# A change to a kernel

A Trainium2 kernel in raw Bass. Each change is traced through the code before it is run; then its result is given, and at the end why.

## The inputs

From the reference program:

~~~python
kernel_name = 'mk_gnn_resnorm_d1_gnn_r8_b59937'
_drawn_inputs = setup_inputs
def setup_inputs(seed: int=0):
    np.random.seed(seed)
    _w = jnp.asarray
    def _rec_inputs():
        import jax
        import jax.numpy as jnp
        _gk = jax.random.key(seed)
        x = 3.989e-05 + 0.1 * jax.random.normal(jax.random.fold_in(_gk, 1), (12500, 64), jnp.float32)
        _s = jax.random.randint(jax.random.fold_in(_gk, 2), (100000,), 0, 12500, jnp.int32)
        _d = jax.random.randint(jax.random.fold_in(_gk, 3), (100000,), 0, 12500, jnp.int32)
        _loop = jnp.arange(12500, dtype=jnp.int32)
        src = jnp.concatenate([_s, _d, _loop])
        dst = jnp.concatenate([_d, _s, _loop])
        _o = jnp.argsort(dst, stable=True)
        src = src[_o]
        dst = dst[_o]
        edge_type_64 = jax.random.randint(jax.random.fold_in(_gk, 12), (212500,), 0, 64, jnp.int32)
        return (x, src, dst, edge_type_64)
    x, src, dst, edge_type_64 = _rec_inputs()
    def _L0_gnn_setup():
        import jax, jax.numpy as jnp
        import numpy as np
        N_HOPS = 2
        NEG_SLOPE = 0.2
        def _hop(emb, head, tail, rel_e, W, N):
            a_input = jnp.concatenate([emb[head], emb[tail]], axis=-1)
            e = jnp.sum(a_input @ W * rel_e, axis=-1)
            e = jax.nn.leaky_relu(e, NEG_SLOPE)
            seg_max = jax.ops.segment_max(e, head, num_segments=N)
            ex = jnp.exp(e - seg_max[head])
            denom = jax.ops.segment_sum(ex, head, num_segments=N)
            alpha = ex / denom[head]
            agg = jax.ops.segment_sum(emb[tail] * alpha[:, None], head, num_segments=N)
            return agg + emb
        key = jax.random.key(seed)
        k1, k2, k3, k4, k5 = jax.random.split(key, 5)
        N, E, D, R = (12500, 200000, 64, 64)
        edge_index = jax.random.randint(k1, (2, E), 0, N, dtype=jnp.int64)
        edge_type = jax.random.randint(k2, (E,), 0, R, dtype=jnp.int64)
        entity_emb = jax.random.normal(k3, (N, D), dtype=jnp.float32) * 0.1
        relation_emb = jax.random.normal(k4, (R, D), dtype=jnp.float32) * 0.1
        W = jax.random.normal(k5, (2 * D, D), dtype=jnp.float32) * 0.1
        return {'edge_index': edge_index, 'edge_type': edge_type, 'entity_emb': entity_emb, 'relation_emb': relation_emb, 'W': W}
    _L0_gnn_all = _L0_gnn_setup()
    _L0_gnn_in = {k: v for k, v in _L0_gnn_all.items() if k in ('relation_emb', 'W')}
    del _L0_gnn_all
    return {'x': x, 'src': src, 'dst': dst, 'edge_type_64': edge_type_64, 'L0_gnn_relation_emb': _L0_gnn_in['relation_emb'], 'L0_gnn_W': _L0_gnn_in['W']}
def setup_inputs(seed=0):
    import zlib
    import numpy as np
    out = dict(_drawn_inputs(seed))
    spreads = {}
    factors = {'L0_gnn_relation_emb': 4.163, 'L0_gnn_W': 4.238}
    for name, (base, spread) in spreads.items():
        noise = np.random.default_rng([zlib.crc32(name.encode()), seed]).standard_normal(out[name].shape)
        drawn = base * np.exp(spread * noise) if base else spread * noise
        out[name] = jnp.asarray(drawn.astype(out[name].dtype))
    for name, factor in factors.items():
        out[name] = (out[name] * factor).astype(out[name].dtype)
    return out
~~~

## The kernel

This version passes the check below. Parts that the changes do not touch are left out, as marked.

~~~python
import concourse.bass as bass
from concourse import mybir
from contextlib import ExitStack
def gnn_kernel(nc, x, src, dst, etype, rel, W, out):
    f32, i32, bf16 = mybir.dt.float32, mybir.dt.int32, mybir.dt.bfloat16
    ALU, ACT, AX = mybir.AluOpType, mybir.ActivationFunctionType, mybir.AxisListType
    L = 128
    N, D = x.shape
    E = src.shape[0]
    T = rel.shape[0]
    HOPS = 2
    NB = -(-(N + 1) // L)
    NP = NB * L
    COLS = -(-E // (L * 64)) * 64
# ... lines 15 to 19 left out
    V = D + 1
    S = V + 1
    RW = D + T + 3
# ... lines 23 to 28 left out
    ctx = ExitStack()
    with ctx:
        def sem(name):
            return ctx.enter_context(nc.semaphore(name))
        def sb(scope, name, shape, dt=f32):
            return scope.enter_context(nc.sbuf_tensor(name, shape, dt))
        def pb(scope, name, shape, dt=f32):
            return scope.enter_context(nc.psum_tensor(name, shape, dt))
        def reached(step, k):
            return not isinstance(step, int) or step >= k
        class Chain:
            def __init__(self, eng, s, start=0, turn=None):
                self.eng, self.sem, self.n, self.base, self.turn = eng, s, start, 0, turn
            def __call__(self, ins):
                ins.then_inc(self.sem, 1)
                self.n += 1
                self.eng.wait_ge(self.sem, self.base + self.n)
                if self.turn is not None:
                    self.eng.sem_inc(self.turn, 1)
        def rounds(eng, chain, n, links, body, peel=1):
            for i in range(peel):
                body(i)
            before = chain.n
            with eng.Fori(peel, n) as i:
                chain.base = (i - peel) * links
                body(i)
                assert chain.n == before + links, chain.n - before
            chain.n, chain.base = before + (n - peel) * links, 0
# ... lines 57 to 63 stand in the diff
        pbase = sb(ctx, "pbase", [L, 1])
        base = sb(ctx, "base", [L, NB])
        cnt = sb(ctx, "cnt", [L, NB])
        startix = sb(ctx, "startix", [L, NB], i32)
        endix = sb(ctx, "endix", [L, NB], i32)
        has = sb(ctx, "has", [L, NB])
        emb = sb(ctx, "emb", [L, NB, D])
        wqp = sb(ctx, "wqp", [D, 2 * T])
        psc_sem, pcar, hf_ok, six_ok = sem("p_scattered"), sem("p_carried"), sem("hf_ok"), sem("six_ok")
        pcarry = sb(ctx, "pcarry", [L, T])
# ... lines 74 to 80 stand in the diff
        hfirst = sb(ctx, "hfirst", [L, 1], i32)
        cutT = sb(ctx, "cutT", [S, L])
        res = sb(ctx, "res", [L, NB, D])
        dve_links, act_links, pe_links, pool_links = (sem(n) for n in ("dve_links", "act_links", "pe_links", "pool_links"))
        turns, pe_turns = sem("pool_turns"), sem("pe_turns")
        chain_at = {"dve": 0, "act": 0, "pool": 0}
        def one_hot(table, digits, width, q, r):
            return nc.vector.tensor_tensor(
                table[:, r, :, :, :], iota2[:, 0:width, :].unsqueeze(1).to_broadcast([L, 2, width, 2]),
                digits[:, bass.ds(4 * q, 4)].rearrange("p (a c) -> p a c", c=2).unsqueeze(2).to_broadcast([L, 2, width, 2]),
                ALU.is_equal)
        tables = ExitStack()
        ps = sb(tables, "ps0", [L, NB, T])
# ... lines 94 to 100 left out
        before = sb(early, "before", [1, RW])
# ... lines 102 to 109 left out
        x_zero = sem("x_zero")
        tqw, node_T, node_e, node_m, node_q = (sem(n) for n in ("tqw", "node_T", "node_e", "node_m", "node_q"))
        hloads, loads, const, wqp_ok = (sem(n) for n in ("hloads", "loads", "const", "wqp_ok"))
        with ExitStack() as s0:
            raw = sb(s0, "raw", [L, 3, KB, L], i32)
            rawf = sb(s0, "rawf", [L, 3, KB, L])
# ... lines 116 to 122 stand in the diff
            pads, rawf_ok, tr_ok, ev_ok, w_tr, w_ev, win_tr, win_ev, lim_ok, lim_tr = (sem(n) for n in (
                "pads", "rawf_ok", "tr_ok", "ev_ok", "w_tr", "w_ev", "win_tr", "win_ev", "lim_ok", "lim_tr"))
            GT = KB // 4 + 1
            full = (KB - 1) * L * L
# ... lines 127 to 129 left out
            WC = COLS // 4
            block = s0.enter_context(nc.Block())
            @block.sync
            def _(sp):
# ... lines 134 to 144 left out
                sp.dma_start(w1[0:T, 2, :], rel).then_inc(loads, 16)
# ... lines 146 to 150 left out
            def _(gp):
# ... lines 152 to 157 left out
                gp.wait_ge(pads, 6)
                nc.gpsimd.affine_select(out=ident[:, :], in_=onesf[:, :], pattern=[[-1, L]], compare_op=ALU.is_equal,
                                        fill=0.0, base=0, channel_multiplier=1).then_inc(const, 1)
                nc.gpsimd.affine_select(out=trif[:, :], in_=onesf[:, :], pattern=[[1, L]], compare_op=ALU.is_gt,
# ... lines 162 to 168 stand in the diff
                nc.gpsimd.iota(pcol[:, :], pattern=[[0, 1]], base=0, channel_multiplier=1,
                               allow_small_or_imprecise_dtypes=True).then_inc(const, 1)
            @block.tensor
            def _(pe):
                pe.wait_ge(const, 6)
                for n, k in enumerate((2, 0, 1)):
                    pe.wait_ge(rawf_ok, n + 1)
                    for g in range(GT):
# ... lines 177 to 179 left out
                        for t in range(4 * g, min(4 * g + 4, KB)):
                            last = nc.tensor.transpose(psA[m % 4][:, (t % 4) * L:(t % 4 + 1) * L], rawf[:, k, t, :], ident[:, :])
                        last.then_inc(tr_ok, 1)
                pe.wait_ge(loads, 16 * n_loads)
                for k in range(3):
                    last = nc.tensor.transpose(psw[0:D, k * D:(k + 1) * D], w1[:, k, :], ident[0:D, 0:D])
                last.then_inc(w_tr, 1)
                pe.wait_ge(w_ev, 1)
                nc.tensor.matmul(psw[0:D, 0:T], wT[:, 0, :], wT[:, 2, :], start=True, stop=True)
                nc.tensor.matmul(psw[0:D, T:2 * T], wT[:, 1, :], wT[:, 2, :], start=True, stop=True).then_inc(w_tr, 1)
# ... lines 190 to 196 left out
            def _(act):
# ... lines 198 to 205 left out
                nc.scalar.copy(wqp[:, :], psw[0:D, 0:2 * T]).then_inc(wqp_ok, 1)
            @block.vector
            def _(dve):
# ... lines 209 to 223 left out
                for k in range(4):
                    dve.wait_ge(win_tr, k + 1)
                    last = nc.vector.tensor_scalar(t0b[:, k * WC // 4:(k + 1) * WC // 4], psA[k][:, 0:WC // 4], float(NP - L), None, ALU.min)
# ... lines 227 to 234 left out
                nc.vector.tensor_tensor(lim[:, 4:5], lim[:, 2:3], lim[:, 3:4], ALU.mult).then_inc(lim_ok, 1)
# ... lines 236 to 242 left out
        with ExitStack() as s1:
# ... lines 244 to 252 left out
            z_ok, oh_ok, h_used, cnt_ok, pre_ok, stg_ok = (sem(n) for n in ("z_ok", "oh_ok", "h_used", "cnt_ok", "pre_ok", "stg_ok"))
# ... lines 254 to 256 left out
            def _(sp):
                sp.wait_ge(z_ok, 1)
                with sp.Fori(0, ZR) as i:
                    sp.dma_start(xz[:, bass.ds(i * 16 * T, 16 * T)], zeros[:, :]).then_inc(x_zero, 16)
# ... lines 261 to 263 left out
                sp.dma_start(tq[:, D:D + T].rearrange("(b p) d -> p b d", p=L), qs[:, :, :]).then_inc(tqw, 16)
                sp.wait_ge(tqw, 48)
            @block.tensor
            def _(pe):
                def body(i, nodes=False):
                    for u in range(8):
                        q = 8 * i + u
                        pe.wait_ge(oh_ok, q + 1)
                        for c in range(4):
                            last = nc.tensor.matmul(psc[:, 0:NB], pairl[:, u % 4, c // 2, :, c % 2], pairb[:, u % 4, c // 2, :, c % 2],
                                                    start=isinstance(i, int) and i == 0 and u == 0 and c == 0,
                                                    stop=isinstance(i, int) and i == HR - 1 and u == 7 and c == 3)
                        last.then_inc(h_used, 1)
                        if nodes and u == 2:
                            pe.wait_ge(stg_ok, i)
                            pe.sem_inc(pe_turns, 1)
                            nc.tensor.transpose(psE[:, 0, :], stage[:, 0, :], ident[:, :])
                            nc.tensor.transpose(psE[:, 1, :], stage[:, 1, :], ident[:, :]).then_inc(node_T, 1)
                        if nodes and u == 5:
                            pe.wait_ge(node_e, i)
                            nc.tensor.matmul(psQ[:, 0, :], eT[:, 0, :], wqp[:, :], start=True, stop=True)
                            nc.tensor.matmul(psQ[:, 1, :], eT[:, 1, :], wqp[:, :], start=True, stop=True).then_inc(node_m, 1)
# ... lines 286 to 294 left out
            def _(act):
                with act.Fori(1, NB // 2 + 1) as i:
                    b = 2 * i - 2
                    nc.scalar.copy(stage[:, :, :], emb[:, bass.ds(b, 2), :]).then_inc(stg_ok, 1)
# ... lines 299 to 302 left out
                    nc.scalar.copy(ps[:, bass.ds(b, 2), :], psQ[:, 0:2, T:2 * T]).then_inc(node_q, 1)
            @block.vector
            def _(dve):
                link = Chain(dve, dve_links, chain_at["dve"])
                nc.vector.memset(zeros[:, :], 0.0).then_inc(z_ok, 1)
                def body(i):
                    for u in range(8):
                        q = 8 * i + u
                        if reached(q, 4):
                            dve.wait_ge(h_used, q - 3)
                        one_hot(pairl, hl, L, q, u % 4)
                        one_hot(pairb, hb, NB, q, u % 4).then_inc(oh_ok, 1)
# ... lines 315 to 324 left out
        with ExitStack() as s3:
# ... lines 326 to 336 left out
            rankix = sb(s3, "rankix", [L, 4, 8], i32)
            tix = sb(s3, "tix", [L, 2, 16], i32)
            recst = sb(s3, "recst", [L, 4, 8, RW])
            psT = [pb(s3, f"psT{k}", [L, 2, 4, L], bf16) for k in range(2)]
            psU = pb(s3, "psU", [L, 2, 4, L], bf16)
            psS = pb(s3, "psS", [L, 4, L])
            psG = pb(s3, "psG", [L, 4, L])
            psH = pb(s3, "psH", [L, 4, L])
            psR = [pb(s3, f"psR{k}", [L, 4, D + T]) for k in range(2)]
            oh2, t_ok, h_ok, same_ok, g_ok, oT_ok, r_ok, s_ok, m_ok, grp_ok, tix_ok, rmm_ok, row_out, sp_turns, dve_turns = (sem(n) for n in (
                "oh2", "t_ok", "h_ok", "same_ok", "g_ok", "oT_ok", "r_ok", "s_ok", "m_ok", "grp_ok", "tix_ok", "rmm_ok", "row_out", "sp_turns", "dve_turns"))
            win_ok = [sem(f"win_ok{k}") for k in range(4)]
            scat = [sem(f"scat{k}") for k in range(4)]
            OUT = 8 * 16
            RR = Q4 // 8
            block = s3.enter_context(nc.Block())
            @block.sync
            def _(sp):
                def windows(i):
                    for u in range(8):
                        q = 8 * i + u
                        if reached(q, 4):
                            sp.wait_ge(rmm_ok, q - 3)
                            sp.sem_inc(sp_turns, 1)
                        t0 = sp.value_load(t0i[0:1, bass.ds(q, 1)], min_val=0, max_val=NP - L)
                        sp.dma_start(win[:, u % 4, 0, :], tq[bass.ds(t0, L), :]).then_inc(win_ok[u % 4], 16)
# ... lines 363 to 368 left out
                with sp.Else():
                    sp.sem_inc(sp_turns, 1)
            @block.gpsimd
            def _(gp):
                def rows_in(q, u):
                    if reached(q, 4):
                        gp.wait_ge(rmm_ok, q - 3)
                        gp.sem_inc(turns, 1)
# ... lines 377 to 381 left out
                def scatter(g, n):
                    gp.wait_ge(row_out, 2 * n + 2)
                    gp.sem_inc(turns, 1)
                    gp.wait_ge(grp_ok, n + 1)
                    gp.sem_inc(turns, 1)
# ... lines 387 to 390 left out
                def both(i):
                    for h in range(2):
                        gp.wait_ge(tix_ok, 2 * i + h + 1)
                        gp.sem_inc(turns, 1)
# ... lines 395 to 418 left out
            def _(dve):
                link = Chain(dve, dve_links, chain_at["dve"])
                def counts(q, u):
                    dve.wait_ge(h_ok, q + 1)
                    if reached(q, 1):
                        dve.wait_ge(r_ok, q)
                    nc.vector.tensor_tensor(ring_r[:, u % 4, :, :], psH[:, :, 0:NB],
                                            ring_r[:, (u - 1) % 4, 3:4, :].to_broadcast([L, 4, NB]), ALU.add).then_inc(r_ok, 1)
                def priors(q, u):
                    dve.wait_ge(same_ok, q + 1)
                    nc.vector.scalar_tensor_tensor(prior[:, u % 2, :, :], psS[:, :, :], 2.0,
                                                   trib[:, :].unsqueeze(1).to_broadcast([L, 4, L]),
                                                   ALU.is_equal, ALU.mult).then_inc(s_ok, 1)
                def ranks(q, u, i):
                    g, k = (u // 2) % 4, u % 2
                    if k == 0:
                        if reached(q, 8):
                            dve.wait_ge(scat[g], OUT * (i + u // 8))
                            dve.sem_inc(dve_turns, 1)
                        nc.vector.tensor_copy(recst[:, g, :, TAIL:RW], recc[:, :, bass.ds(4 * q, 8)].rearrange("p k c -> p c k"))
                    dve.wait_ge(g_ok, q + 1)
# ... lines 440 to 442 left out
                    nc.vector.tensor_reduce(rank[:, :], masked[:, :, :], AX.X, ALU.add).then_inc(m_ok, 1)
                    dve.wait_ge(m_ok, q + 1)
                    last = nc.vector.tensor_copy(rankix[:, g, 4 * k:4 * k + 4], rank[:, :])
                    if k == 1:
                        last.then_inc(grp_ok, 1)
                def body(i):
                    for u in range(8):
                        q = 8 * i + u
                        if u % 4 == 0:
                            if reached(q, 8):
                                dve.wait_ge(rmm_ok, q - 4)
                                dve.sem_inc(dve_turns, 1)
                            nc.vector.tensor_copy(tix[:, u // 4, :], recc[:, 0, bass.ds(4 * q, 16)]).then_inc(tix_ok, 1)
                        one_hot(pairl, hl, L, q, u % 4)
                        one_hot(pairb, hb, NB, q, u % 4)
                        one_hot(pairt, ub, L, q, u % 4).then_inc(oh2, 1)
                        if reached(q, 1):
                            counts(q - 1, u - 1)
                        if reached(q, 2):
                            priors(q - 2, u - 2)
                        if reached(q, 3):
                            ranks(q - 3, u - 3, i)
# ... lines 465 to 473 left out
            def _(pe):
                def pair(table, u, c):
                    return table[:, u % 4, c // 2, :, c % 2]
                def flip(q, u):
# ... lines 478 to 480 left out
                    for c in range(4):
                        nc.tensor.transpose(psT[u % 2][:, 0, c, :], pair(pairl, u, c), identb[:, :])
                        nc.tensor.transpose(psT[u % 2][0:NB, 1, c, :], pair(pairb, u, c), identb[:, :])
                        last = nc.tensor.transpose(psU[:, 0, c, :], pair(pairt, u, c), identb[:, :])
                    last.then_inc(t_ok, 1)
                def hist(q, u):
                    if reached(q, 1):
                        pe.wait_ge(r_ok, q)
                    for c in range(4):
                        for b in range(c + 1):
                            last = nc.tensor.matmul(psH[:, c, 0:NB], pair(pairl, u, b), pair(pairb, u, b), start=b == 0, stop=b == c)
                    last.then_inc(h_ok, 1)
                def same(q, u):
# ... lines 494 to 496 left out
                    for c in range(4):
                        nc.tensor.matmul(psS[:, c, :], oTb[:, u % 4, c, :], oTb[:, u % 4, c, :], start=True, stop=False)
                        last = nc.tensor.matmul(psS[:, c, :], oTc[:, u % 4, c, :], oTc[:, u % 4, c, :], start=False, stop=True)
                    last.then_inc(same_ok, 1)
                def rows_of(q, u, n, fit):
# ... lines 502 to 504 left out
                    for c in range(4):
                        last = nc.tensor.matmul(psR[u % 2][:, c, :], oTt[:, u % 4, c, :], win[:, u % 4, 0 if fit else c, :], start=True, stop=True)
                    last.then_inc(rmm_ok, 1)
                def candidates(q, u):
# ... lines 509 to 512 left out
                    for c in range(4):
                        r = ring_r[:, u % 4, c - 1, :] if c else ring_r[:, (u - 1) % 4, 3, :]
                        nc.tensor.matmul(psG[:, c, 0:NB], oTf[:, u % 4, c, :], r, start=True, stop=False)
                        last = nc.tensor.matmul(psG[:, c, 0:NB], prior[:, u % 2, c, :], pair(pairb, u, c), start=False, stop=True)
                    last.then_inc(g_ok, 1)
                def program(fit):
                    def body(i):
                        for u in range(8):
                            q = 8 * i + u
                            flip(q, u)
                            hist(q, u)
                            if reached(q, 1):
                                same(q - 1, u - 1)
                                rows_of(q - 1, u - 1, 2 * i + (u - 1) // 4 + 1, fit)
                            if reached(q, 2):
                                candidates(q - 2, u - 2)
# ... lines 529 to 542 left out
            def _(act):
                def rows_out(q, u, i):
                    g, k = (u // 2) % 4, u % 2
                    act.wait_ge(rmm_ok, q + 1)
                    if k == 0 and reached(q, 8):
                        act.wait_ge(scat[g], OUT * (i + u // 8))
                    nc.scalar.copy(recst[:, g, 4 * k:4 * k + 4, 0:D + T], psR[u % 2][:, :, :]).then_inc(row_out, 1)
                def body(i):
                    for u in range(8):
                        q = 8 * i + u
                        act.wait_ge(t_ok, q + 1)
                        if reached(q, 4):
                            act.wait_ge(g_ok, q - 3)
                            act.wait_ge(rmm_ok, q - 3)
                        nc.scalar.copy(oTb[:, u % 4, :, :], psT[u % 2][:, 0, :, :])
                        nc.scalar.copy(oTc[:, u % 4, :, :], psT[u % 2][0:NB, 1, :, :])
                        nc.scalar.copy(oTf[:, u % 4, :, :], psT[u % 2][:, 0, :, :])
                        nc.scalar.copy(oTt[:, u % 4, :, :], psU[:, 0, :, :]).then_inc(oT_ok, 1)
                        if reached(q, 2):
                            rows_out(q - 2, u - 2, i)
# ... lines 563 to 569 left out
        seg_sum, cut_ok, cutT_ok = sem("seg_sum"), sem("cut_ok"), sem("cutT_ok")
        with ExitStack() as s4:
            hff = sb(s4, "hff", [L, 3])
            rl = sem("rl")
# ... lines 574 to 591 left out
            def _(dve):
# ... lines 593 to 603 left out
                link(nc.vector.tensor_copy(res[:, :, :], emb[:, :, :]))
                chain_at["dve"] = link.n
        tables.close()
        J = 16
        B = COLS // J
# ... lines 609 to 614 stand in the diff
        xl = [sem(f"xl{k}") for k in range(2)]
        so = [sem(f"so{k}") for k in range(2)]
        tl_ok, tlT_ok, aw2_ok, ex2_ok, cv_ok, cvT_ok, fx, d_ok, e2_ok, fix_ok, sq_ok, sqr_ok, row_ok, sr_ok, out_ok, y_ok = (sem(n) for n in (
            "tl_ok", "tlT_ok", "aw2_ok", "ex2_ok", "cv_ok", "cvT_ok", "fx", "d_ok", "e2_ok", "fix_ok", "sq_ok", "sqr_ok", "row_ok", "sr_ok", "out_ok", "y_ok"))
        e_new, T_new, eT_new, m_new, p_new = (sem(n) for n in ("e_new", "T_new", "eT_new", "m_new", "p_new"))
        lots0 = NB // 7
        rows_ok = [sem(f"rows_ok{g}") for g in range(NB // 7)]
        NG = 7
        NS = NB // NG
        for hop in range(HOPS):
            with ExitStack() as s6:
                ix = sb(s6, f"ix{hop}", [L, 4, J], i32)
                sorted_rows = hop == 0
                G = sb(s6, f"G{hop}", [L, 4, J, RW if sorted_rows else D + T])
                Xb = sb(s6, f"Xb{hop}", [L, 2, J, T])
# ... lines 630 to 637 stand in the diff
                dd = sb(s6, f"dd{hop}", [L, J])
                aw = sb(s6, f"aw{hop}", [L, 2, 2, J])
                ew = sb(s6, f"ew{hop}", [L, 2, 2, J])
                WR = sb(s6, f"WR{hop}", [L, V, J + 1])
                AE = sb(s6, f"AE{hop}", [L, 2, V, J + 1])
                ST = sb(s6, f"ST{hop}", [L, 2, V, J + 1])
# ... lines 644 to 653 left out
                hb0 = hop * B
                hr0 = hop * BR
                xv = x_head.rearrange("(p j) t -> p j t", p=L)
                sv = states.rearrange("(p j) t -> p j t", p=L)
                @block.sync
                def _(sp):
                    def load(b, u, i):
                        if reached(b, 2):
                            sp.wait_ge(pin_ok, hb0 + b - 1)
                        sp.dma_start(Xb[:, u % 2, :, :], xv[:, bass.ds(b * J, J), :]).then_inc(xl[u % 2], 16)
                    def store(b, u, i):
                        sp.wait_ge(or_ok, hb0 + b + 1)
                        sp.dma_start(sv[:, bass.ds(b * J, J), :], OR[:, u % 2, :, :]).then_inc(so[u % 2], 16)
                    def records(b, u):
                        if reached(b, 4):
# ... lines 669 to 686 stand in the diff
                    with sp.Fori(1, BR - 1) as i:
                        body(i)
                    body(BR - 1, True)
                    store(B - 2, 2, 0)
                    store(B - 1, 3, 0)
                    for k in range(2):
                        sp.wait_ge(so[k], 16 * (B // 2) * (hop + 1))
# ... lines 694 to 701 stand in the diff
                            gp.sem_inc(turns, 1)
                        p = u % 2
                        nc.gpsimd.tensor_tensor(dif[:, p, 1:J], G[:, u, 1:J, HEAD], G[:, u, 0:J - 1, HEAD], ALU.subtract)
                        link(nc.gpsimd.tensor_tensor(dif[:, p, 0:1], G[:, u, 0:1, HEAD], G[:, (u - 1) % 4, J - 1:J, HEAD], ALU.subtract))
                        link(nc.gpsimd.tensor_tensor(dif[:, p, :], dif[:, p, :], dif[:, p, :], ALU.mult))
                        link(nc.gpsimd.tensor_scalar(dif[:, p, :], dif[:, p, :], -1.0, 1.0, ALU.mult, ALU.add))
                        link(nc.gpsimd.tensor_scalar(kn[:, p, 0, :], dif[:, p, :], 0.0, None, ALU.max))
                        link(nc.gpsimd.tensor_scalar(kn[:, p, 1, :], kn[:, p, 0, :], -NEG, NEG, ALU.mult, ALU.add))
                        at = bass.ds(b * J, J)
                        nc.gpsimd.tensor_copy(keep[:, at], kn[:, p, 0, :])
# ... lines 712 to 723 stand in the diff
                            gp.wait_ge(ix_ok, b + 1)
                            gp.sem_inc(turns, 1)
                            for j in range(J):
                                nc.gpsimd.indirect_dma_start(
                                    G[:, u, j, :], None, tq, bass.IndirectOffsetOnAxis(ap=ix[:, u, j:j + 1], axis=0),
                                    bounds_check=NP - 1, oob_is_err=False).then_inc(gath[u], 16)
                    if sorted_rows:
# ... lines 731 to 737 stand in the diff
                        pe.wait_ge(cut_ok, 1)
                        nc.tensor.transpose(psx[0:S, 0:L], cut[:, :], ident[:, :]).then_inc(cutT_ok, 1)
                @block.scalar
# ... lines 741 to 746 stand in the diff
                        nc.scalar.copy(KE[:, u % 2, :, 1:J + 1],
                                       keep[:, bass.ds(b * J, J)].unsqueeze(1).to_broadcast([L, T, J])).then_inc(pin_ok, 1)
                    def weigh(b, u):
                        act.wait_ge(a_ok, hb0 + b + 1)
                        nc.scalar.activation(ew[:, u % 2, :, :], aw[:, u % 2, :, :], ACT.Exp).then_inc(m_set, 1)
                        act.wait_ge(m_set, hb0 + b + 1)
                        nc.scalar.copy(AE[:, u % 2, :, 1:J + 1],
                                       ew[:, u % 2, 0:1, :].to_broadcast([L, V, J])).then_inc(ae_ok, 1)
                    def pack(b, u, i):
                        act.wait_ge(st_ok, hb0 + b + 1)
                        if reached(b, 2):
# ... lines 758 to 775 stand in the diff
                @block.vector
                def _(dve):
                    link = Chain(dve, dve_links, chain_at["dve"])
                    def stage_ix(b, u):
# ... lines 780 to 802 stand in the diff
                                                          Mx[:, u, 0:1], ALU.add, ALU.max))
                        link(nc.vector.tensor_tensor(dd[:, :], Mx[:, u, 0:J], neg[:, bass.ds(b * J, J)], ALU.add))
                        nc.vector.tensor_tensor(aw[:, p, 0, :], dd[:, :], Mx[:, u, 1:J + 1], ALU.subtract)
                        nc.vector.tensor_tensor(aw[:, p, 1, :], el[:, :], Mx[:, u, 1:J + 1], ALU.subtract).then_inc(a_ok, 1)
# ... lines 807 to 814 stand in the diff
                        flat = lambda a: a[:, p, :, :].rearrange("p t j -> p (t j)")
                        nc.vector.tensor_tensor_scan(flat(ST), flat(AE), WR[:, :, :].rearrange("p t j -> p (t j)"),
                                                     0.0, ALU.mult, ALU.add).then_inc(st_ok, 1)
                        dve.wait_ge(st_ok, hb0 + b + 1)
                    def body(i, last=False):
                        for u in range(4):
# ... lines 821 to 826 stand in the diff
                    stage_ix(0, 0)
                    stage_ix(1, 1)
                    nc.vector.memset(Mx[:, 3, :], NEG)
                    nc.vector.memset(ST[:, 1, :, :], 0.0)
                    for k in range(2):
# ... lines 832 to 840 stand in the diff
                        assert link.n == before + LINKS, link.n - before
                    link.n, link.base = before + (BR - 2) * LINKS, 0
                    body(BR - 1, True)
                    sums(B - 1, 3)
# ... lines 845 to 847 left out
                    if sorted_rows:
# ... lines 849 to 855 left out
                        nc.vector.tensor_copy(cut[:, :], m1[:, 3:4].to_broadcast([L, S])).then_inc(cut_ok, 1)
# ... lines 857 to 859 left out
            with ExitStack() as s7:
# ... lines 861 to 886 left out
                def _(pe):
# ... lines 888 to 893 left out
                    if not final:
                        for g in range(NS):
# ... lines 896 to 898 left out
                            for k in range(NG):
                                last = nc.tensor.transpose(psE[0:D, k, :], emb[:, g * NG + k, :], ident[:, :])
                            last.then_inc(T_new, 1)
# ... lines 902 to 904 left out
                            for k in range(NG):
                                last = nc.tensor.matmul(psQ[g % 2][:, k, :], eTn[:, g % 2, k, :], wqp[:, :], start=True, stop=True)
                            last.then_inc(m_new, 1)
                @block.scalar
                def _(act):
# ... lines 910 to 919 left out
                    def tables_out(g):
# ... lines 921 to 926 left out
                        nc.scalar.copy(pn[:, part(g), :], psQ[g % 2][:, 0:NG, T:2 * T]).then_inc(p_new, 1)
# ... lines 928 to 973 left out
                def _(dve):
# ... lines 975 to 1001 left out
                    def flat(a, g):
                        return a[:, part(g), :].rearrange("p b d -> p (b d)")
# ... lines 1004 to 1013 left out
                    def unit(g, lot):
                        dve.wait_ge(sr_ok, lot + 1)
                        link(nc.vector.reciprocal(st[:, 0, part(g)], st[:, 2, part(g)]))
                        last = nc.vector.tensor_tensor(emb[:, part(g), :], emb[:, part(g), :], over(0, g), ALU.mult)
# ... lines 1018 to 1088 left out
~~~

## The check

Each version is built for the chip and then run in the instruction-level simulator with its race detector on. The run must end, and the outputs must be finite and agree with the reference within bounds. A version can fail by a data race, a semaphore race, a deadlock, NaN or inf, wrong values, a read of memory that it has not written, or a refusal by the build. The simulator fills memory that was never written with NaN and refuses most reads of bytes that still belong to an earlier tile.

## Change 1, to the kernel above

~~~diff
--- before.py
+++ after.py
@@ -57,7 +57,7 @@
         ident = sb(ctx, "ident", [L, L])
         identb = sb(ctx, "identb", [L, L], bf16)
         pcol = sb(ctx, "pcol", [L, 1])
-        iotaf = sb(ctx, "iotaf", [L, T])
+        iotap = sb(ctx, "iotap", [L, T, 2], bf16)
         trif = sb(ctx, "trif", [L, L])
         trib = sb(ctx, "trib", [L, L], bf16)
         onesf = sb(ctx, "onesf", [L, L])
@@ -74,7 +74,7 @@
         tail_state = sb(ctx, "tail_state", [L, S])
         tmp3 = sb(ctx, "tmp3", [L, NB])
         tails = sb(ctx, "tails", [L, COLS], i32)
-        types = sb(ctx, "types", [L, COLS])
+        types = sb(ctx, "types", [L, COLS], bf16)
         keep = sb(ctx, "keep", [L, COLS])
         neg = sb(ctx, "neg", [L, COLS])
         fixix = sb(ctx, "fixix", [L, 1], i32)
@@ -116,7 +116,7 @@
             w1 = sb(s0, "w1", [D, 3, D])
             wT = sb(s0, "wT", [D, 3, D])
             lim = sb(s0, "lim", [L, 8])
-            headi, digit = tails, types[:, :].bitcast(i32)
+            headi, digit = tails, res[:, :, :].rearrange("p b d -> p (b d)")[:, 0:COLS].bitcast(i32)
             t0b, uf = keep[:, 0:Q4], neg
             psA = [pb(s0, f"psA{k}", [L, 4 * L]) for k in range(4)]
             psw = pb(s0, "psw", [L, 4 * L])
@@ -162,7 +162,7 @@
                                         fill=0.0, base=0, channel_multiplier=-1).then_inc(const, 1)
                 nc.gpsimd.iota(iota2[:, :, :], pattern=[[1, L], [0, 2]], base=0, channel_multiplier=0,
                                allow_small_or_imprecise_dtypes=True).then_inc(const, 1)
-                nc.gpsimd.iota(iotaf[:, :], pattern=[[1, T]], base=0, channel_multiplier=0,
+                nc.gpsimd.iota(iotap[:, :, :], pattern=[[1, T], [0, 2]], base=0, channel_multiplier=0,
                                allow_small_or_imprecise_dtypes=True).then_inc(const, 1)
                 nc.gpsimd.iota(pbase[:, :], pattern=[[0, 1]], base=0, channel_multiplier=COLS,
                                allow_small_or_imprecise_dtypes=True).then_inc(const, 1)
@@ -609,6 +609,7 @@
         BR = B // 4
         ix_ok, pin_ok, a_ok, ae_ok, gfree, st_ok, or_ok, m_set, z_set = (sem(n) for n in (
             "ix_ok", "pin_ok", "a_ok", "ae_ok", "gfree", "st_ok", "or_ok", "m_set", "z_set"))
+        pex_ok, u_ok = sem("pex_ok"), sem("u_ok")
         gath = [sem(f"gath{k}") for k in range(4)]
         recl = [sem(f"recl{k}") for k in range(4)]
         seg_ok, prevh = sem("seg_ok"), sem("prevh")
@@ -630,8 +631,8 @@
                 Pin = sb(s6, f"Pin{hop}", [L, 2, T, J + 1])
                 KE = sb(s6, f"KE{hop}", [L, 2, T, J + 1])
                 Pex = sb(s6, f"Pex{hop}", [L, 2, T, J + 1])
-                U = sb(s6, f"U{hop}", [L, J, T])
-                OHt = sb(s6, f"OHt{hop}", [L, J, T])
+                U = sb(s6, f"U{hop}", [L, 2, J, T])
+                OHt = sb(s6, f"OHt{hop}", [L, J // 2, T, 2], bf16)
                 er = sb(s6, f"er{hop}", [L, J])
                 el = sb(s6, f"el{hop}", [L, J])
                 Mx = sb(s6, f"Mx{hop}", [L, 4, J + 1])
@@ -669,18 +670,19 @@
                             sp.wait_ge(gfree, hb0 + b - 3)
                             sp.wait_ge(seg_ok, b - 2)
                         sp.dma_start(G[:, u % 4, :, :], rv[:, bass.ds(b * J, J), :]).then_inc(recl[u % 4], 16)
-                    load(0, 0, 0)
+                    for b in range(3):
+                        load(b, b, 0)
                     if sorted_rows:
                         sp.dma_start(G[:, 3, J - 1, TAIL:RW], rec[0:EP, :].rearrange("(p j) k -> p j k", p=L)[:, 0, TAIL:RW]).then_inc(prevh, 16)
-                        records(0, 0)
-                        records(1, 1)
+                        for b in range(3):
+                            records(b, b)
                     def body(i, last=False):
                         for u in range(4):
                             b = 4 * i + u
-                            if not (last and u == 3):
-                                load(b + 1, u + 1, i)
-                            if sorted_rows and not (last and u >= 2):
-                                records(b + 2, u + 2)
+                            if not (last and u >= 1):
+                                load(b + 3, u + 3, i)
+                                if sorted_rows:
+                                    records(b + 3, u + 3)
                             if reached(b, 2):
                                 store(b - 2, u - 2, i)
                     body(0)
@@ -694,8 +696,25 @@
                 @block.gpsimd
                 def _(gp):
                     link = Chain(gp, pool_links, turn=turns)
-                    def segments(b, u, i):
-                        gp.wait_ge(recl[u], 16 * (i + 1))
+                    def tail_logits(b, u):
+                        gp.wait_ge(pex_ok, b + 1)
+                        gp.sem_inc(turns, 1)
+                        if reached(b, 2):
+                            gp.wait_ge(a_ok, b - 1)
+                            gp.sem_inc(turns, 1)
+                        nc.gpsimd.tensor_tensor(U[:, u % 2, :, :], Pex[:, u % 2, :, 1:J + 1].rearrange("p t j -> p j t"),
+                                                G[:, u % 4, :, D:D + T], ALU.add).then_inc(u_ok, 1)
+                    def weighted(b, u):
+                        gp.wait_ge(m_set, b + 1)
+                        gp.sem_inc(turns, 1)
+                        if reached(b, 1):
+                            gp.wait_ge(st_ok, b)
+                            gp.sem_inc(turns, 1)
+                        nc.gpsimd.tensor_tensor(WR[:, 0:D, 1:J + 1], G[:, u % 4, :, 0:D].rearrange("p j f -> p f j"),
+                                                ew[:, u % 2, 1:2, :].to_broadcast([L, D, J]), ALU.mult).then_inc(gfree, 1)
+                    def segments(b, step, i):
+                        u = step % 4
+                        gp.wait_ge(recl[u], 16 * (i + step // 4 + 1))
                         gp.sem_inc(turns, 1)
                         if reached(b, 1):
                             gp.wait_ge(seg_ok, b)
@@ -712,12 +731,18 @@
                         nc.gpsimd.tensor_copy(neg[:, at], kn[:, p, 1, :])
                         nc.gpsimd.tensor_copy(tails[:, at], G[:, u, :, TAIL])
                         nc.gpsimd.tensor_copy(types[:, at], G[:, u, :, TYPE]).then_inc(seg_ok, 1)
-                    def body(i):
+                    def from_records(i, last=False):
                         for u in range(4):
                             b = 4 * i + u
-                            if sorted_rows:
-                                segments(b, u, i)
-                                continue
+                            if reached(b, 1):
+                                weighted(b - 1, u - 1)
+                            if not (last and u >= 2):
+                                segments(b + 2, u + 2, i)
+                            if not (last and u == 3):
+                                tail_logits(b + 1, u + 1)
+                    def gathers(i):
+                        for u in range(4):
+                            b = 4 * i + u
                             if reached(b, 4):
                                 gp.wait_ge(gfree, hb0 + b - 3)
                                 gp.sem_inc(turns, 1)
@@ -731,7 +756,14 @@
                         nc.gpsimd.iota(jota[:, :], pattern=[[1, COLS]], base=0, channel_multiplier=0,
                                        allow_small_or_imprecise_dtypes=True).then_inc(seg_sum, 1)
                         gp.wait_ge(prevh, 16)
-                    rounds(gp, link, BR, 20 if sorted_rows else 0, body)
+                        segments(0, 0, 0)
+                        segments(1, 1, 0)
+                        tail_logits(0, 0)
+                        rounds(gp, link, BR - 1, 20, from_records)
+                        from_records(BR - 1, True)
+                        weighted(B - 1, 3)
+                    else:
+                        rounds(gp, link, BR, 0, gathers)
                 if sorted_rows:
                     @block.tensor
                     def _(pe):
@@ -741,6 +773,8 @@
                 def _(act):
                     def pin(b, u, i):
                         act.wait_ge(xl[u % 2], 16 * (hr0 * 2 + 2 * i + u // 2 + 1))
+                        if reached(b, 2):
+                            act.wait_ge(pex_ok, hb0 + b - 1)
                         if sorted_rows:
                             act.wait_ge(seg_ok, b + 1)
                         nc.scalar.copy(Pin[:, u % 2, :, 1:J + 1], Xb[:, u % 2, :, :].rearrange("p j t -> p t j"))
@@ -758,18 +792,22 @@
                             act.wait_ge(so[u % 2], 16 * (hr0 * 2 + 2 * i + u // 2))
                         nc.scalar.copy(OR[:, u % 2, :, 0:V], ST[:, u % 2, :, 1:J + 1].rearrange("p f j -> p j f"))
                         nc.scalar.copy(OR[:, u % 2, :, V], Mx[:, u % 4, 1:J + 1]).then_inc(or_ok, 1)
-                    def body(i):
+                    def body(i, last=False):
                         for u in range(4):
                             b = 4 * i + u
-                            pin(b, u, i)
                             if reached(b, 1):
                                 weigh(b - 1, u - 1)
+                            if not (last and u >= 2):
+                                pin(b + 2, u + 2, i)
                             if reached(b, 2):
                                 pack(b - 2, u - 2, i)
                     act.wait_ge(z_set, hop + 1)
+                    pin(0, 0, 0)
+                    pin(1, 1, 0)
                     body(0)
-                    with act.Fori(1, BR) as i:
+                    with act.Fori(1, BR - 1) as i:
                         body(i)
+                    body(BR - 1, True)
                     weigh(B - 1, 3)
                     pack(B - 2, 2, BR - 1)
                     pack(B - 1, 3, BR - 1)
@@ -780,23 +818,30 @@
                         if sorted_rows:
                             return
                         nc.vector.tensor_copy(ix[:, u % 4, :], tails[:, bass.ds(b * J, J)]).then_inc(ix_ok, 1)
-                    def logits(b, u, i):
+                    def expand(b, u):
                         p, pp = u % 2, (u - 1) % 2
                         dve.wait_ge(pin_ok, hb0 + b + 1)
+                        if reached(b, 1):
+                            dve.wait_ge(pex_ok, hb0 + b)
                         link(nc.vector.tensor_copy(Pin[:, p, :, 0:1],
                                                    Pex[:, pp, :, J:J + 1] if reached(b, 1) else pcarry[:, :].unsqueeze(2)))
                         flat = lambda a: a[:, p, :, :].rearrange("p t j -> p (t j)")
-                        nc.vector.tensor_tensor_scan(flat(Pex), flat(KE), flat(Pin), 0.0, ALU.mult, ALU.add)
-                        link(nc.vector.tensor_tensor(OHt[:, :, :], iotaf[:, :].unsqueeze(1).to_broadcast([L, J, T]),
-                                                     types[:, bass.ds(b * J, J)].unsqueeze(2).to_broadcast([L, J, T]), ALU.is_equal))
+                        nc.vector.tensor_tensor_scan(flat(Pex), flat(KE), flat(Pin), 0.0, ALU.mult, ALU.add).then_inc(pex_ok, 1)
+                    def logits(b, u, i):
+                        p = u % 2
+                        link(nc.vector.tensor_tensor(OHt[:, :, :, :], iotap[:, :, :].unsqueeze(1).to_broadcast([L, J // 2, T, 2]),
+                                                     types[:, bass.ds(b * J, J)].rearrange("p (a c) -> p a c", c=2).unsqueeze(2).to_broadcast([L, J // 2, T, 2]),
+                                                     ALU.is_equal))
                         if sorted_rows:
-                            dve.wait_ge(recl[u], 16 * (i + 1))
+                            dve.wait_ge(u_ok, b + 1)
                         else:
                             dve.wait_ge(gath[u], 16 * J * (i + 1))
-                        link(nc.vector.tensor_tensor(U[:, :, :], Pex[:, p, :, 1:J + 1].rearrange("p t j -> p j t"),
-                                                     G[:, u, :, D:D + T], ALU.add))
-                        link(nc.vector.tensor_tensor(U[:, :, :], U[:, :, :], OHt[:, :, :], ALU.mult))
-                        link(nc.vector.tensor_reduce(er[:, :], U[:, :, :], AX.X, ALU.add))
+                            dve.wait_ge(pex_ok, hb0 + b + 1)
+                            link(nc.vector.tensor_tensor(U[:, p, :, :], Pex[:, p, :, 1:J + 1].rearrange("p t j -> p j t"),
+                                                         G[:, u, :, D:D + T], ALU.add))
+                        sums_of = U[:, p, :, :].rearrange("p (a c) t -> p a c t", c=2)
+                        link(nc.vector.tensor_tensor(sums_of, sums_of, OHt[:, :, :, :].rearrange("p a t c -> p a c t"), ALU.mult))
+                        link(nc.vector.tensor_reduce(er[:, :], U[:, p, :, :], AX.X, ALU.add))
                         link(nc.vector.scalar_tensor_tensor(el[:, :], er[:, :], 0.2, er[:, :], ALU.mult, ALU.max))
                         link(nc.vector.tensor_copy(Mx[:, u, 0:1], Mx[:, (u - 1) % 4, J:J + 1]))
                         link(nc.vector.tensor_tensor_scan(Mx[:, u, 1:J + 1], neg[:, bass.ds(b * J, J)], el[:, :],
@@ -807,8 +852,9 @@
                     def sums(b, u):
                         p, pp = u % 2, (u - 1) % 2
                         dve.wait_ge(ae_ok, hb0 + b + 1)
-                        nc.vector.tensor_tensor(WR[:, 0:D, 1:J + 1], G[:, u % 4, :, 0:D].rearrange("p j f -> p f j"),
-                                                ew[:, p, 1:2, :].to_broadcast([L, D, J]), ALU.mult).then_inc(gfree, 1)
+                        if not sorted_rows:
+                            nc.vector.tensor_tensor(WR[:, 0:D, 1:J + 1], G[:, u % 4, :, 0:D].rearrange("p j f -> p f j"),
+                                                    ew[:, p, 1:2, :].to_broadcast([L, D, J]), ALU.mult).then_inc(gfree, 1)
                         nc.vector.tensor_copy(WR[:, D, 1:J + 1], ew[:, p, 1, :])
                         link(nc.vector.tensor_copy(WR[:, :, 0:1], ST[:, pp, :, J:J + 1]))
                         dve.wait_ge(gfree, hb0 + b + 1)
@@ -821,6 +867,8 @@
                             b = 4 * i + u
                             if not (last and u >= 2):
                                 stage_ix(b + 2, u + 2)
+                            if not (last and u == 3):
+                                expand(b + 1, u + 1)
                             logits(b, u, i)
                             if reached(b, 1):
                                 sums(b - 1, u - 1)
@@ -832,9 +880,10 @@
                         nc.vector.memset(KE[:, k, :, 0:1], 0.0)
                         link(nc.vector.memset(AE[:, k, :, 0:1], 0.0))
                     nc.vector.memset(dd[:, 0:1], 0.0).then_inc(z_set, 1)
+                    expand(0, 0)
                     body(0)
                     before = link.n
-                    LINKS = 4 * 10
+                    LINKS = 4 * (9 if sorted_rows else 10)
                     with dve.Fori(1, BR - 1) as i:
                         link.base = (i - 1) * LINKS
                         body(i)
~~~

### Trace

1. The diff, hunk by hunk.
 - `iotaf` f32 [L,T] becomes `iotap` bf16 [L,T,2].
 - `types` becomes bf16.
 - `digit` moves from `types` to the first COLS words of `res`.
 - The Pool iota now fills `iotap`.
 - New semaphores `pex_ok` and `u_ok`.
 - `U` gets 2 slots; `OHt` becomes bf16 [L,J/2,T,2].
 - SP: three `load` calls, then `prevh`, then three `records`; the body fetches b+3.
 - Pool: `tail_logits`, `weighted`, `segments(b, step, i)`, `from_records`, `gathers`; the round calls change.
 - ACT: `pin` waits on `pex_ok` and runs two blocks ahead; the last trip is peeled.
 - DVE: `expand` split from `logits`; `sums` drops its product in hop 0; `LINKS` becomes 9 or 10.

2. Constants. N=12500 gives NB=98 and NP=12544. E=212500 gives COLS=26*64=1664. Then J=16, B=104, BR=26, V=65, RW=131. Per partition: `U` grows by 4096 bytes, `OHt` shrinks from 4096 to 2048, `types` from 6656 to 3328, and `iotap` stays at 256. The net is smaller, so no space question arises.

3. Does `digit` fit in `res`? `res` has 98*64=6272 words per partition and 1664 are taken, contiguous, so the rearrange and bitcast are sound. The printed write `link(nc.vector.tensor_copy(res[:, :, :], emb[:, :, :]))` is in s4, after s0. The lines that use `digit` are left out. Nothing printed conflicts.

4. Is the bf16 one-hot exact and legal? Types 0 to 63 and iota values 0 to 63 are exact in bf16. `types[:, at]` viewed as (a c) with a=8, c=2, broadcast over T, matches [L,8,64,2]. That is a partition dim and three free dims, the shape already used by `one_hot`. `sums_of` [p,8,2,64] matches `OHt` rearranged to p a c t. All operands are in SBUF from partition 0, so the quadrant hazard of the Trainium skill's VectorE page does not arise. `iotap` is written on Pool with a `const` increment, the count unchanged.

5. Link counts. DVE, hop 0: `expand` 1; `logits` OHt, mult, reduce, el, Mx copy, Mx scan and dd make 7; `sums` 1. That is 9 per block, matching `4 * 9`. Hop 1 adds the U sum, 10. Pool: five links in `segments`, four calls per trip, 20. All match the asserts.

6. Can `expand(b+1)` overwrite `Pex` while Pool reads it? It fills the slot of b-1. DVE has run `logits(b-1)` before, whose `dve.wait_ge(u_ok, b + 1)` at that block means `tail_logits(b-1)` is complete. With b=5: `expand(6)` follows `logits(4)`, which waited for u_ok 5. Closed.

7. Can `tail_logits(b)` overwrite `U` too early? It waits `a_ok` at b-1, so `logits(b-2)` has ended its reduce. For b=2 that is a_ok 1. Closed. Its G rows are covered by `segments(b)`, which waits on `recl` earlier on Pool: `segments(0)`, `segments(1)`, `tail_logits(0)`, then `segments(2)`, `tail_logits(1)`. For step 5 in trip i, slot 1 waits 16*(i+2), the right count for block 4i+5.

8. Now the SP preamble for hop 0, where `sorted_rows` is true and hb0=0. The order is `for b in range(3): load(b, b, 0)`, then the `prevh` DMA, then `records(0..2)`. Does every load in the preamble pass? `load` holds `if reached(b, 2): sp.wait_ge(pin_ok, hb0 + b - 1)`.
 - b=0: `reached(0,2)` is false, DMA to Xb slot 0.
 - b=1: false, DMA to Xb slot 1.
 - b=2: the step is the Python int 2, so `reached` is true and SP waits for pin_ok >= 1. Slot 0 is being reused, so the wait has a purpose.

9. Who raises `pin_ok` to 1? The printed increment is ACT's KE copy at the end of `pin`, `.then_inc(pin_ok, 1)`. ACT runs `act.wait_ge(z_set, hop + 1)`, then `pin(0, 0, 0)`. `pin(0)` waits xl[0] at 16, which `load(0)` supplies, skips the `pex_ok` wait, then meets `if sorted_rows: act.wait_ge(seg_ok, b + 1)`, that is seg_ok >= 1.

10. Who raises `seg_ok` to 1? The last copy of `segments(0)` on Pool: `nc.gpsimd.tensor_copy(types[:, at], ...).then_inc(seg_ok, 1)`. Before it, Pool runs `gp.wait_ge(prevh, 16)`, and `segments(0, 0, 0)` runs `gp.wait_ge(recl[0], 16)`. The DMAs that increment `prevh` and `recl[0]` are the `prevh` transfer and `records(0)`. Both stand after `load(2)` in SP's stream, and SP is stopped at the wait in `load(2)`.

11. Can the ring open elsewhere? `pin_ok`, `recl` and `seg_ok` are created just before the hop loop, so no earlier phase raised them. DVE cannot help: `expand(0)` waits pin_ok 1 itself. No other printed line issues a transfer on `recl[0]` or `prevh`. Omitted lines 644 to 653 precede the Block's engine sections and cannot be quoted, but the printed producers stand in those sections. The cycle is SP `load(2)` -> ACT `pin(0)` -> Pool `segments(0)` -> SP `prevh`/`records(0)`.

12. Why did the older preamble escape? It issued only `load(0)`, then `prevh`, `records(0)` and `records(1)`; `load(2)` came in `body(0)` at u=1, after those transfers were issued. pin_ok 1 could then be reached. The change reverses exactly that order.

13. Remaining places, briefly. Hop 1 has no `seg_ok` wait in `pin`, so its `load(2)` would pass through pin_ok 105. `weighted(b)` waits `m_set` at b+1 for ew and `st_ok` at b for WR, and `sums` waits `gfree` before its scan. `records(b)` with b>=4 waits gfree b-3, and `weighted(b-4)` follows `tail_logits(b-4)` through m_set, a_ok and u_ok. `pin(b+2)` waits pex_ok at b+1 before refilling Pin and KE. None fails.

14. Weighing. Nothing printed suggests a build refusal or an earlier race. The stop in steps 8 to 10 is met on every schedule in the first hop, before any block is processed: SP, ACT, Pool and DVE wait on each other. The forecast is a deadlock.

Verdict before the run: it deadlocks (chance of passing: 3 in 100).

### Result

The version deadlocked.

~~~text
DeadlockException: Deadlock detected!
simulate(): machine quiescent with 11 timeline(s) still parked — deadlock:
  Core 0: PL waits for SP, SP waits for ACT, ACT waits for PL.
  The program has branches, so an instruction said to be still to come may never run.
  Core 0: PL is stuck at I-4712 (EventSemaphore, just before kernel.py:723): prevh (Sem183) is 0 and must be >= 16. SP I-4537 (DMACopy, kernel.py:676) would add 16, but comes 1 instruction after I-4536, where SP is stuck.
  Core 0: SP is stuck at I-4536 (DMACopy, kernel.py:664): pin_ok (Sem164) is 0 and must be >= 1. ACT I-5250 (TensorCopy, kernel.py:781) would add 1, but comes 1 instruction after I-5249, where ACT is stuck; 23 more instructions would add to it.
  Core 0: ACT is stuck at I-5249 (TensorCopy, kernel.py:780): seg_ok (Sem182) is 0 and must be >= 1. PL I-4732 (TensorCopy, kernel.py:733) would add 1, but comes 15 instructions after I-4712, where PL is stuck; 11 more instructions would add to it.
  Core 0: PE is stuck at I-5243 (Matmult, kernel.py:771): cut_ok (Sem160) is 
~~~

## Trying a fix

Steps 8 to 10 found this ring. SP is stuck at I-4536 (`pin_ok` 0, needs 1), ACT at I-5249 (`seg_ok` 0, needs 1), PL at I-4712 (`prevh` 0, needs 16). The repair must issue `prevh` and the records before block 2's load. The PE line is cut.

~~~diff
--- before.py
+++ after.py
@@ -671,5 +671,5 @@
                             sp.wait_ge(seg_ok, b - 2)
                         sp.dma_start(G[:, u % 4, :, :], rv[:, bass.ds(b * J, J), :]).then_inc(recl[u % 4], 16)
-                    for b in range(3):
+                    for b in range(2):
                         load(b, b, 0)
                     if sorted_rows:
@@ -677,4 +677,5 @@
                         for b in range(3):
                             records(b, b)
+                    load(2, 2, 0)
                     def body(i, last=False):
                         for u in range(4):
~~~

`load(0)`, `load(1)`, `prevh` and `records(0..2)` need no wait, so Pool reaches `seg_ok` 1, ACT `pin_ok` 1, and `load(2)` passes. It still precedes `records(3)`, whose overwrite of the `prevh` row in slot 3 is thereby ordered after `segments(0)`. Later, `load(b + 3)` needs only `pin(b + 1)`, fed by records already issued. DMA counts and space stay. The remaining risk is a race hidden behind the stop, perhaps resting on left-out lines. Chance of passing: 80 in 100.

The patched version passed the check.

The run confirms that the patch cures the deadlock: block 2's load stays in the preamble, with its `pin_ok` wait intact. The race that the forecast feared, partly on left-out lines, did not show; the patched version was not run on a chip. All that is given up is that load's early issue, now behind `prevh` and three `records`. The run with the patch showed no other fault, and the change's other hunks were not tested alone.

## Why change 1 failed

The deciding rule comes from the code: an engine's stream stops at an unmet wait, so if the increments that the wait still needs lie behind it, directly or through other engines that it holds up, the wait is never met. Before the change, the order of issue protected these lines: the `prevh` transfer and the first two `records` came before any `load` that waits.

A chip would hang too: the Trainium skill's page on debugging hangs lists unsatisfiable semaphore waits as a cause.

The trace in hindsight. The forecast was right, and by the reported cause. Steps 8 to 10 decided it, and step 12 correctly names the old order.

Step 11, "No other printed line issues a transfer on `recl[0]`", is false: `records(b + 3, u + 3)` in the body reaches block 4, slot 0. It stands later in the same SP stream, so the cycle holds.

Step 14, "SP, ACT, Pool and DVE wait on each other", is false: the cycle has three engines, SP, ACT and Pool, and none of them waits on DVE there. DVE is only held up by it, at `pin_ok`.

Step 1, "`LINKS` becomes 9 or 10", is false as written: the code sets `LINKS = 4 * (9 if sorted_rows else 10)`, that is 36 or 40 per trip. The 9 and 10 are links per block, as step 5 counts them, so nothing else in the trace rests on the slip.

Step 13's "None fails" could not be tested by the failing run, which stopped too early. The patched version keeps those lines unchanged and passed, which agrees with it.

To carry over. When a prefetch depth grows and transfers are hoisted into a preamble, run each hoisted call's conditional wait with its literal index, and check that the increment it needs does not depend, directly or through other engines, on anything that now stands after it in the same engine's stream.
